# A change to a kernel

A Trainium2 kernel in raw Bass. Each change is traced through the code before it is run; then its result is given, and at the end why.

## The inputs

From the reference program:

~~~python
kernel_name = 'mk_sandwich_d1_jaxref_r8_2ba04a'
_drawn_inputs = setup_inputs
def setup_inputs(seed: int=0):
    np.random.seed(seed)
    _w = jnp.asarray
    def _L0_attn_setup():
        import jax, jax.numpy as jnp
        import numpy as np
        DIM = 512
        N_HEADS = 32
        N_KV_HEADS = 8
        HEAD_DIM = DIM // N_HEADS
        N_REP = N_HEADS // N_KV_HEADS
        THETA = 10000.0
        B, S = (4, 128)
        def _rope_cos_sin(seq_len):
            freqs = 1.0 / THETA ** (jnp.arange(0, HEAD_DIM, 2, dtype=jnp.float32) / HEAD_DIM)
            t = jnp.arange(seq_len, dtype=jnp.float32)
            ang = jnp.outer(t, freqs)
            return (jnp.cos(ang), jnp.sin(ang))
        def _apply_rope(x, cos, sin):
            xr = x[..., 0::2]
            xi = x[..., 1::2]
            c = cos[None, :, None, :]
            s = sin[None, :, None, :]
            out_r = xr * c - xi * s
            out_i = xr * s + xi * c
            return jnp.stack([out_r, out_i], axis=-1).reshape(x.shape)
        key = jax.random.key(seed)
        ks = jax.random.split(key, 5)
        sc = 1.0 / np.sqrt(DIM).astype(np.float32)
        x = jax.random.normal(ks[0], (B, S, DIM), jnp.float32)
        wq = jax.random.normal(ks[1], (DIM, N_HEADS * HEAD_DIM), jnp.float32) * sc
        wk = jax.random.normal(ks[2], (DIM, N_KV_HEADS * HEAD_DIM), jnp.float32) * sc
        wv = jax.random.normal(ks[3], (DIM, N_KV_HEADS * HEAD_DIM), jnp.float32) * sc
        wo = jax.random.normal(ks[4], (N_HEADS * HEAD_DIM, DIM), jnp.float32) * sc
        return {'x': x, 'wq': wq, 'wk': wk, 'wv': wv, 'wo': wo}
    _L0_attn_in = _L0_attn_setup()
    def _L0_ffn_setup():
        import jax, jax.numpy as jnp
        import numpy as np
        BATCH, TOK, DIM, OUT = (4, 256, 512, 512)
        E, R, TOP_K = (8, 16, 2)
        SCALING = 16.0 / R
        key = jax.random.key(seed)
        ks = jax.random.split(key, 6)
        return {'x': jax.random.normal(ks[0], (BATCH, TOK, DIM), dtype=jnp.float32), 'W_base': jax.random.normal(ks[1], (OUT, DIM), dtype=jnp.float32) / np.sqrt(DIM), 'b_base': jax.random.normal(ks[2], (OUT,), dtype=jnp.float32) * 0.01, 'W_gate': jax.random.normal(ks[3], (E, DIM), dtype=jnp.float32) * 0.01, 'A': jax.random.normal(ks[4], (E, R, DIM), dtype=jnp.float32) / np.sqrt(DIM), 'B': jax.random.normal(ks[5], (OUT, OUT // OUT * R * 0 + R), dtype=jnp.float32)[None].repeat(E, 0) * 0.0 + jax.random.normal(ks[5], (E, OUT, R), dtype=jnp.float32) * 0.02}
    _L0_ffn_in = _L0_ffn_setup()
    _d = {'L0_attn_x': _L0_attn_in['x'], 'L0_attn_wq': _L0_attn_in['wq'], 'L0_attn_wk': _L0_attn_in['wk'], 'L0_attn_wv': _L0_attn_in['wv'], 'L0_attn_wo': _L0_attn_in['wo'], 'L0_ffn_W_base': _L0_ffn_in['W_base'], 'L0_ffn_b_base': _L0_ffn_in['b_base'], 'L0_ffn_W_gate': _L0_ffn_in['W_gate'], 'L0_ffn_A': _L0_ffn_in['A'], 'L0_ffn_B': _L0_ffn_in['B']}
    _x0 = _d['L0_attn_x']
    _d['L0_attn_x'] = jax.random.normal(jax.random.fold_in(jax.random.key(seed), 1), (4, 256, 512), dtype=_x0.dtype)
    del _x0
    return _d
def setup_inputs(seed=0):
    import zlib
    import numpy as np
    out = dict(_drawn_inputs(seed))
    spreads = {}
    factors = {'L0_ffn_b_base': 8.0}
    for name, (base, spread) in spreads.items():
        noise = np.random.default_rng([zlib.crc32(name.encode()), seed]).standard_normal(out[name].shape)
        drawn = base * np.exp(spread * noise) if base else spread * noise
        out[name] = jnp.asarray(drawn.astype(out[name].dtype))
    for name, factor in factors.items():
        out[name] = (out[name] * factor).astype(out[name].dtype)
    return out
~~~

## The kernel

This version passes the check below. Parts that the changes do not touch are left out, as marked.

~~~python
import math
from contextlib import ExitStack
import numpy as np
import concourse.bass as bass
from concourse import mybir
F32 = mybir.dt.float32
F32R = mybir.dt.float32r
BF16 = mybir.dt.bfloat16
U32 = mybir.dt.uint32
ALU = mybir.AluOpType
ACT = mybir.ActivationFunctionType
AX = mybir.AxisListType
P = 128
BATCH, SEQ, DIM = 4, 256, 512
HEADS, KV_HEADS, HEAD_DIM = 32, 8, 16
REP = HEADS // KV_HEADS
FREQS = HEAD_DIM // 2
EXPERTS, RANK = 8, 16
EPS = 1e-5
TOKENS = BATCH * SEQ
TILES = TOKENS // P
KC = DIM // P
HALF = TOKENS // 2
GROUP_KV = 4
GROUP_HEADS = GROUP_KV * REP
GROUPS = BATCH * KV_HEADS // GROUP_KV
UNITS = BATCH * KV_HEADS
PARTS = 3
MAX_PARTS = 2
RUNS = ((0, 3), (3, 2), (5, 1))
TERMS = 6
SROWS = TERMS * HEAD_DIM
TROWS = SROWS + MAX_PARTS
RING = 5
PRING = 8
ST_LAG = 9
MAX_LAG = 6
PV_LAG = 14
STEPS = 4 * (GROUPS - 1) + PV_LAG + 3
MAX_STEP = {4 * gi + MAX_LAG - (gi == GROUPS - 1): gi for gi in range(GROUPS)}
LOADS = {7: 4, 15: 5, 18: 6, 22: 7}
VECTOR_OUT = 5
EARLY = {UNITS + ST_LAG - 1: 0, STEPS - 2: 1}
EARLY_OUT = {UNITS + 3: 0, UNITS + ST_LAG: 1}
VECTOR_ATTN = {UNITS: 0, UNITS + 4: 1}
SPREADS = {21: (0,), 25: (1,), UNITS + 1: (2, 3), 37: (4,), 41: (5,), 45: (6,), 49: (7,)}
POWER_TILE = 2
ROPE_3 = {0: 1, 1: 2}
MATMULS_4 = (1, 1, 1, 1, 1)
ROTATE_4, SPLIT_HIGH_4, SPLIT_MIDDLE_4, WRITE_4 = 5, 10, 12, 14
SPLIT_WEIGHTS = {15 + j: j for j in range(8)}
CAT = DIM + EXPERTS * RANK + EXPERTS
CATH = CAT // 2
YB = DIM - CATH
MASKED = -(2.0 ** 127)
def build(nc, x, wq, wk, wv, wo, wcat, lora_b, bias, tables, ident, maskq, iota, out):
    ctx = ExitStack()
    with ctx:
        place = {}
        def sb(name, shape, dt=F32):
            place[name] = nc.sbuf_base
            return ctx.enter_context(nc.sbuf_tensor(name, shape, dt))
        def over(name, shape, region, column):
            return nc.alloc_sbuf_tensor_at(name, shape, F32R, offset=place[region] + 4 * column)
        def sem(name):
            return ctx.enter_context(nc.semaphore(name))
# ... lines 67 to 71 left out
        tab_sb = region_c[:, 3072:4096].rearrange("p (a n) -> p a n", a=4)
        parts = region_c[:, 4096:7168].bitcast(BF16).rearrange("p (a i s n) -> p a i s n", a=2, i=2, s=PARTS)
# ... lines 74 to 89 left out
        kst = sb("kst", [P, RING, GROUP_KV, SEQ], BF16)
# ... lines 91 to 114 left out
        rope_t = region_a[:, 4096:8192].rearrange("p (a b n) -> p a b n", a=2, b=4)
        rot = region_a[:, 8192:10240].rearrange("p (a b n) -> p a b n", a=2, b=2)
        resid = region_a[:, 10240:12288].rearrange("p (a b n) -> p a b n", a=2, b=2)
        probs = region_a[:, :].rearrange("p (u a n) -> p u a n", u=PRING, a=3)
        region_b = sb("region_b", [P, RING * 2048])
        qst = region_b[:, :].bitcast(BF16).rearrange("p (s h n) -> p s h n", s=RING, h=GROUP_HEADS)
# ... lines 121 to 129 left out
        out_sb = region_b[:, 5632:6656].rearrange("p (a n) -> p a n", a=2)
        ps = ctx.enter_context(nc.psum_tensor("ps", [P, 8, 512], F32))
        q_scr = nc.dram_tensor("q_scr", [2, BATCH, PARTS * HEAD_DIM, GROUP_HEADS, SEQ], BF16, kind="Internal").ap()
        k_scr = nc.dram_tensor("k_scr", [2, SROWS, KV_HEADS, HALF], BF16, kind="Internal").ap()
        r_scr = nc.dram_tensor("r_scr", [GROUPS, 64, 64], F32, kind="Internal").ap()
        x_loaded = [sem(f"x_loaded{t}") for t in range(TILES)]
        ident_loaded = sem("ident_loaded")
# ... lines 137 to 151 left out
        proj_psum = sem("proj_psum")
        v_psum = sem("v_psum")
        v_ready = sem("v_ready")
        rope_mul = sem("rope_mul")
        rot_r = sem("rot_r")
        rot_i = sem("rot_i")
        part_h = sem("part_h")
        resid1 = [sem("resid1_r"), sem("resid1_i")]
        part_m = sem("part_m")
        part_l = [sem("part_l_r"), sem("part_l_i")]
        late_copied = sem("late_copied")
        late_multiplied = sem("late_multiplied")
        late_rotated = sem("late_rotated")
        late_left = sem("late_left")
        late_low = sem("late_low")
        scr_written = [sem(f"scr_written{i}") for i in range(5)]
        k_written = [sem(f"k_written{i}") for i in range(2)]
        qk_loaded = [sem(f"qk_loaded{i}") for i in range(RING)]
        s0_psum = sem("s0_psum")
        s12_psum = sem("s12_psum")
        s0_free = sem("s0_free")
# ... lines 173 to 215 left out
        SETS = [(0, 0), "K", (0, 1), (1, 0), (1, 1)]
        SET_BANKS = [(2, 3), (4, 5), (6, 7), (2, 3), (4, 5)]
        set_of = {s: i for i, s in enumerate(SETS)}
        WRITES_Q, WRITES_K = 16 * 2 * PARTS, 16 * 2 * len(RUNS)
        LOADS_QK = 16 * (len(RUNS) + 1)
        quarters = [(w[:, j, :], h[:, j, :], l[:, j, :]) for w, h, l in ((wo_sb, wo_h, wo_l), (wcat_sb, wcat_h, wcat_l))
                    for j in range(4)]
        def wait_o(engine, count):
            late = count - 2 * VECTOR_OUT
            engine.wait_ge(o_ready[late > 0], late if late > 0 else count)
        def copy_o(engine, copy, gi, qt):
            engine.wait_ge(o_psum, 2 * gi + qt + 1)
            if gi >= 2 and qt == 0:
                engine.wait_ge(den_loaded[(gi - 2) % 4], 16 * ((gi - 2) // 4 + 1))
                engine.wait_ge(num_loaded[(gi - 2) % 4], 64 * ((gi - 2) // 4 + 1))
            copy(o_sb[:, gi % 2, :, qt * P:(qt + 1) * P], ps[:, 6 + qt, :].rearrange("p (r n) -> p r n", r=REP))\
                .then_inc(o_ready[gi >= VECTOR_OUT], 1)
        def store_half(engine, half):
            t, cols = TILES - 1, slice(half * DIM // 2, (half + 1) * DIM // 2)
            engine.wait_ge(last_ready, half + 1)
            engine.dma_start(out[t * P:(t + 1) * P, cols], out_sb[:, t % 2, cols]).then_inc(last_stored[half], 16)
        block = ctx.enter_context(nc.Block())
        @block.sync
        def _(sp):
            sp.dma_start(x_sb[:, 0, :], x[0:P, :]).then_inc(x_loaded[0], 16)
# ... lines 241 to 256 left out
            def write_q(i):
                half, g = SETS[i]
                dst = q_scr[g, 2 * half:2 * half + 2].rearrange("b (s i f) h n -> s i (f h) b n", s=PARTS, i=2)
                for part in range(PARTS):
                    for ri in range(2):
                        if part == 0:
                            sp.wait_ge(part_h, 2 * i + 1 + ri)
                        elif part == 1:
                            sp.wait_ge(part_m, 2 * i + 1 + ri)
                        elif i == 4:
                            sp.wait_ge(late_low, ri + 1)
                        else:
                            sp.wait_ge(part_l[ri], i + 1)
                        sp.dma_start(dst[part, ri], parts[:, i % 2, ri, part, :].rearrange("p (b n) -> p b n", b=2))\
                            .then_inc(scr_written[i], 16)
            def write_k(part, half):
                i = set_of["K"]
                first, count = RUNS[part]
                dst = k_scr[half].rearrange("(s i f) h n -> i (f h) s n", s=TERMS, i=2)
                for ri in range(2):
                    if part == 0:
                        sp.wait_ge(part_h, 2 * i + 1 + ri)
                    elif part == 1:
                        sp.wait_ge(part_m, 2 * i + 1 + ri)
                    else:
                        sp.wait_ge(part_l[ri], i + 1)
                    rows = parts[half * 64:half * 64 + 64, i % 2, ri, part:part + 1, :]
                    sp.dma_start(dst[ri, :, first:first + count, :], rows.broadcast_to([64, count, HALF]))\
                        .then_inc(k_written[half], 16)
            def wait_ring(gi):
                if gi >= RING:
                    sp.wait_ge(t_psum, 2 * GROUP_KV * (gi - RING + 1))
                elif gi >= 2:
                    sp.wait_ge(xnt_psum, TILES)
            def load_q(gi):
                b, g = divmod(gi, 2)
                sp.wait_ge(scr_written[set_of[b // 2, g]], WRITES_Q)
                wait_ring(gi)
                for first, count in RUNS:
                    sp.dma_start(qst[first * HEAD_DIM:(first + count) * HEAD_DIM, gi % RING, :, :],
                                 q_scr[g, b, 0:count * HEAD_DIM, :, :]).then_inc(qk_loaded[gi % RING], 16)
            def load_k(gi):
                b, g = divmod(gi, 2)
                sp.wait_ge(k_written[b // 2], WRITES_K)
                wait_ring(gi)
                sp.dma_start(kst[0:SROWS, gi % RING, :, :],
                             k_scr[b // 2, :, g * GROUP_KV:(g + 1) * GROUP_KV, (b % 2) * SEQ:(b % 2 + 1) * SEQ])\
                    .then_inc(qk_loaded[gi % RING], 16)
            def stack_max(gi):
                sp.wait_ge(mrow_ready, gi + 1)
                for part in range(MAX_PARTS):
                    sp.dma_start(qst[SROWS + part:SROWS + part + 1, gi % RING, :, :],
                                 mrow[part * GROUP_HEADS:(part + 1) * GROUP_HEADS, gi % 2, :])\
                        .then_inc(mrow_stacked[gi % 2], 16)
# ... lines 311 to 321 left out
            def store_rden(gi):
                sp.wait_ge(rden_ready, gi + 1)
                sp.dma_start(r_scr[gi], rden_pk[64 * (gi % 2):64 * (gi % 2) + 64, :]).then_inc(rden_stored[gi % 2], 16)
            def spread_rden(gi):
# ... lines 326 to 330 left out
                sp.dma_start(rden_bc[64 * g:64 * g + 64, :],
                             src.unsqueeze(0).broadcast_to([HEAD_DIM, GROUP_KV, REP * SEQ])).then_inc(rden_loaded[gi % 4], 16)
            write_q(0)
            load_q(0)
            load_q(2)
            for part in range(PARTS):
                for half in range(2):
                    write_k(part, half)
            load_k(0)
            load_k(1)
            write_q(2)
            load_q(1)
            load_k(2)
            load_k(3)
            load_q(3)
# ... lines 346 to 369 left out
        def _(pool):
# ... lines 371 to 373 left out
            pool.wait_ge(pool_const, 2)
            pool.memset(v_aug[:, :, :, HEAD_DIM:HEAD_DIM + 1], 1.0).then_inc(pool_const, 1)
            pool.wait_ge(pool_const, 3)
            pool.memset(kst[SROWS:TROWS, :, :, :], 1.0).then_inc(pool_const, 1)
            pool.wait_ge(pool_const, 4)
            for i in range(len(SETS) - 1):
                a = i % 2
                pool.wait_ge(rope_mul, i + 1)
                if i >= 2:
                    pool.wait_ge(part_l[1], i - 1)
                    pool.wait_ge(part_h, 2 * (i - 2) + 2)
                pool.tensor_tensor(rot[:, a, 1, :], rope_t[:, a, 2, :], rope_t[:, a, 3, :], ALU.add).then_inc(rot_i, 1)
                pool.wait_ge(rot_i, i + 1)
                pool.wait_ge(part_h, 2 * i + 2)
                pool.tensor_tensor(resid[:, a, 1, :], rot[:, a, 1, :], parts[:, a, 1, 0, :], ALU.subtract)\
                    .then_inc(resid1[1], 1)
                pool.wait_ge(resid1[1], i + 1)
                pool.wait_ge(part_m, 2 * i + 2)
                pool.tensor_tensor(parts[:, a, 1, 2, :], resid[:, a, 1, :], parts[:, a, 1, 1, :], ALU.subtract)\
                    .then_inc(part_l[1], 1)
            def rotate_late():
                cos, sin = (tab_sb[:, j, :].unsqueeze(1).broadcast_to([P, 2, SEQ]) for j in range(2))
                re, im = (late_set[:, i, :].rearrange("p (b n) -> p b n", b=2) for i in range(2))
                pool.wait_ge(late_copied, 2)
                for j, (val, table) in enumerate(((re, cos), (im, sin), (re, sin), (im, cos))):
                    pool.tensor_tensor(late_mul[:, j, :].rearrange("p (b n) -> p b n", b=2), val, table, ALU.mult)\
                        .then_inc(late_multiplied, 1)
                for i, op in enumerate((ALU.subtract, ALU.add)):
                    pool.wait_ge(late_multiplied, 2 * i + 2)
                    pool.tensor_tensor(late_rot[:, i, :], late_mul[:, 2 * i, :], late_mul[:, 2 * i + 1, :], op)\
                        .then_inc(late_rotated, 1)
# ... lines 405 to 421 left out
            def attn_low_part(b):
                pool.wait_ge(attn_high, b + 1)
                pool.wait_ge(attn_low, b)
                pool.tensor_tensor(attn_l[:, b, :], attn_t[:, b, :], attn_h[:, b % 2, :].bitcast(F32), ALU.subtract)\
                    .then_inc(attn_low, 1)
# ... lines 427 to 478 left out
        def _(act):
            act.wait_ge(pool_const, 1)
            def bring_table(k, t):
                nc.scalar.activation(unused[:, k, t:t + 1], eps_sb[:, 0:1], (ACT.Exp, ACT.Sqrt)[k])
            bring_table(1, TILES)
            def sqrt(k, t):
                act.wait_ge(var_ready[k], t + 1)
                nc.scalar.activation(std[:, k, t:t + 1], mv[:, k, t, 1:2], ACT.Sqrt, bias=eps_sb[:, 0:1])\
                    .then_inc(std_ready[k], 1)
            def copy_xnt(t):
                act.wait_ge(xnt_psum, t + 1)
                nc.scalar.copy(xn_t[:, :, t * P:(t + 1) * P], ps[:, t % 2, :].rearrange("p (c n) -> p c n", c=KC))\
                    .then_inc(xnt_ready, 1)
            def split_high(i):
                a = i % 2
                for ri, ready in enumerate((rot_r, rot_i)):
                    if i == 4:
                        act.wait_ge(late_rotated, ri + 1)
                    else:
                        act.wait_ge(ready, i + 1)
                    if i >= 2:
                        if SETS[i - 2] == "K":
                            act.wait_ge(k_written[0], WRITES_K)
                            act.wait_ge(k_written[1], WRITES_K)
                        else:
                            act.wait_ge(scr_written[i - 2], WRITES_Q)
                    nc.scalar.copy(parts[:, a, ri, 0, :], (late_rot if i == 4 else rot[:, a])[:, ri, :])\
                        .then_inc(part_h, 1)
            def split_middle(i):
                a = i % 2
                for ri in range(2):
                    if i == 4:
                        act.wait_ge(late_left, ri + 1)
                    else:
                        act.wait_ge(resid1[ri], i + 1)
                    nc.scalar.copy(parts[:, a, ri, 1, :], late_resid[ri] if i == 4 else resid[:, a, ri, :])\
                        .then_inc(part_m, 1)
            def copy_v(g):
                act.wait_ge(v_psum, g + 1)
                act.wait_ge(pool_const, 3)
                for i in range(4):
                    last = nc.scalar.copy(v_aug[:, 4 * g + i, :, 0:HEAD_DIM],
                                          ps[:, 6 + g, i * P:(i + 1) * P].rearrange("p (h d) -> p h d", d=HEAD_DIM))
                last.then_inc(v_ready, 1)
# ... lines 523 to 535 left out
            copy_v(1)
            for i in range(1, 4):
                split_high(i)
                split_middle(i)
            def normalise(k, t, dst, src, ready):
                nc.scalar.activation(dst, src, ACT.Identity, scale=rstd[:, k, t:t + 1],
                                     bias=nmr[:, k, t:t + 1]).then_inc(ready, 1)
            def attn_high_part(b):
                act.wait_ge(attn_ready, b + 1)
# ... lines 545 to 589 left out
            for n in range(STEPS):
                u = n - ST_LAG
                if 0 <= u < UNITS:
                    act.wait_ge(t_psum, 2 * u + 1)
                    if u == 0:
                        act.wait_ge(proj_psum, len(SETS))
                        act.wait_ge(v_psum, 2)
                    if u == 2:
                        act.wait_ge(rot_r, 4)
                        act.wait_ge(rot_i, 4)
                    if u == 5:
                        act.wait_ge(part_l[0], 4)
                        act.wait_ge(part_l[1], 4)
                    if u >= PRING:
                        act.wait_ge(o_psum, 2 * ((u - PRING) // 4 + 1))
                    nc.scalar.activation(probs[:, u % PRING, 0, :], ps[:, 3, :], ACT.Exp,
                                         scale=float(HEAD_DIM) ** -0.5).then_inc(exp_done, 1)
                    act.wait_ge(t_psum, 2 * u + 2)
                    nc.scalar.activation(probs[:, u % PRING, 1:3, :], ps[:, 4:6, :], ACT.Exp,
# ... lines 609 to 619 left out
                if n in SPLIT_WEIGHTS:
                    j = SPLIT_WEIGHTS[n]
                    if j == 0:
                        act.wait_ge(late_loaded, 80)
                    if j == 4:
                        act.wait_ge(scr_written[3], WRITES_Q)
                        act.wait_ge(scr_written[4], WRITES_Q)
                    whole, high, low = quarters[j]
                    nc.scalar.copy(high, whole).then_inc(weight_high, 1)
                if n == ROTATE_4:
                    act.wait_ge(proj_psum, len(SETS))
                    for i in range(2):
                        nc.scalar.copy(late_set[:, i, :], ps[:, SET_BANKS[4][i], :]).then_inc(late_copied, 1)
                if n == SPLIT_HIGH_4:
                    split_high(4)
# ... lines 635 to 644 left out
        def _(dve):
            chained = [0]
            def link(*instructions):
                for ins in instructions:
                    ins.then_inc(dve_chain, 1)
                chained[0] += len(instructions)
                dve.wait_ge(dve_chain, chained[0])
            def ln_stats(k, t, src):
                link(nc.vector.bn_stats(stats[:, k, t, :], src))
                nc.vector.bn_aggr(mv[:, k, t, :], stats[:, k, t, :]).then_inc(var_ready[k], 1)
# ... lines 655 to 662 left out
            def ln_apply(k, t, dst, src):
                return nc.vector.tensor_scalar(dst, src, mv[:, k, t, 0:1], rstd[:, k, t:t + 1],
                                               ALU.subtract, ALU.mult)
            def input_norm(t):
                ln_scale(0, t)
                ln_apply(0, t, xn_sb[:, t, :], x_sb[:, t, :]).then_inc(xn_ready, 1)
# ... lines 669 to 677 left out
            nc.vector.tensor_copy(mask_bf[:, :, :], mask_f[:, :].unsqueeze(1).broadcast_to([P, REP, P]))\
                .then_inc(bf_const, 1)
            dve.wait_ge(tab_loaded, 16)
            def rope(i, step):
                a = i % 2
                if step == 0:
                    tab = 2 if SETS[i] == "K" else 0
                    cos, sin = (tab_sb[:, tab + j, :].unsqueeze(1).broadcast_to([P, 2, SEQ]) for j in range(2))
                    re, im = (ps[:, bank, :].rearrange("p (b n) -> p b n", b=2) for bank in SET_BANKS[i])
                    dve.wait_ge(proj_psum, i + 1)
                    if i >= 2:
                        dve.wait_ge(rot_r, i - 1)
                        dve.wait_ge(rot_i, i - 1)
                    for j, (val, table) in enumerate(((re, cos), (im, sin), (re, sin), (im, cos))):
                        last = nc.vector.tensor_tensor(rope_t[:, a, j, :].rearrange("p (b n) -> p b n", b=2), val,
                                                       table, ALU.mult)
                    last.then_inc(rope_mul, 1)
                elif step == 1:
                    dve.wait_ge(rope_mul, i + 1)
                    if i >= 2:
                        dve.wait_ge(part_l[0], i - 1)
                    nc.vector.tensor_tensor(rot[:, a, 0, :], rope_t[:, a, 0, :], rope_t[:, a, 1, :], ALU.subtract)\
                        .then_inc(rot_r, 1)
                    dve.wait_ge(part_h, 2 * i + 1)
                    nc.vector.tensor_tensor(resid[:, a, 0, :], rot[:, a, 0, :], parts[:, a, 0, 0, :], ALU.subtract)\
                        .then_inc(resid1[0], 1)
                else:
                    dve.wait_ge(resid1[0], i + 1)
                    dve.wait_ge(part_m, 2 * i + 1)
                    nc.vector.tensor_tensor(parts[:, a, 0, 2, :], resid[:, a, 0, :], parts[:, a, 0, 1, :],
                                            ALU.subtract).then_inc(part_l[0], 1)
            for i in range(3):
                for step in range(3):
                    rope(i, step)
            rope(3, 0)
            def invert(gi):
                rows = slice(64 * (gi % 2), 64 * (gi % 2) + 64)
                dve.wait_ge(den_loaded[gi % 4], 16 * (gi // 4 + 1))
                if gi >= 2:
                    dve.wait_ge(rden_stored[gi % 2], 16 * (gi // 2))
                nc.vector.reciprocal(rden_pk[rows, :], den_pk[rows, :]).then_inc(rden_ready, 1)
            def divide_and_split(b):
                for g in range(2):
# ... lines 721 to 816 left out
            for n in range(STEPS):
# ... lines 818 to 827 left out
                if k == 0 and 1 <= gi <= GROUPS:
# ... lines 829 to 832 left out
                        dve.wait_ge(mt_psum, gi - 1)
                    link(nc.vector.tensor_copy(high, full))
                    nc.vector.tensor_tensor(low, full, high, ALU.subtract).then_inc(nmax_split, 1)
                if n in ROPE_3:
                    rope(3, ROPE_3[n])
                gi, r = divmod(n - PV_LAG, 4)
                if r in (0, 2) and VECTOR_OUT <= gi < GROUPS:
                    copy_o(dve, nc.vector.tensor_copy, gi, r // 2)
# ... lines 841 to 853 left out
        def _(pe):
# ... lines 855 to 863 left out
            def project(i, first=0, count=2 * KC):
                if i >= 3:
                    pe.wait_ge(rope_mul, i - 2)
                if SETS[i] == "K":
                    pe.wait_ge(wk_loaded, 16)
                    pe.wait_ge(xnt_ready, TILES)
                    for ri in range(2):
                        for c in range(KC):
                            for half in range(2):
                                last = nc.tensor.matmul(ps[64 * half:64 * half + 64, SET_BANKS[i][ri], :],
                                                        wk_sb[:, c, 64 * ri:64 * ri + 64],
                                                        xn_t[:, c, half * HALF:(half + 1) * HALF],
                                                        start=(c == 0), stop=(c == KC - 1))
                else:
                    half, g = SETS[i]
                    pe.wait_ge(wq_loaded[g], 16)
                    if i == 2:
                        pe.wait_ge(v_ready, 2)
                    pe.wait_ge(xnt_ready, 4 * half + 4)
                    for m in range(first, first + count):
                        ri, c = divmod(m, KC)
                        col = (2 * g + ri) * P
                        last = nc.tensor.matmul(ps[:, SET_BANKS[i][ri], :], wq_sb[:, c, col:col + P],
                                                xn_t[:, c, half * HALF:(half + 1) * HALF],
                                                start=(c == 0), stop=(c == KC - 1))
                if first + count == 2 * KC:
                    last.then_inc(proj_psum, 1)
            def project_v(t):
                pe.wait_ge(wv_loaded, 16)
                pe.wait_ge(xnt_ready, t + 1)
                for c in range(KC):
                    last = nc.tensor.matmul(ps[:, 6 + t // 4, (t % 4) * P:(t % 4 + 1) * P],
                                            xn_t[:, c, t * P:(t + 1) * P], wv_sb[:, c, :],
                                            start=(c == 0), stop=(c == KC - 1))
                if t % 4 == 3:
                    last.then_inc(v_psum, 1)
            def turn_and_project_v(first):
                for t in range(first, first + 4):
                    turn_x(t)
                    if t > first:
                        project_v(t - 1)
                project_v(first + 3)
            turn_and_project_v(0)
            project(0)
            turn_and_project_v(4)
            for i in range(1, 4):
                project(i)
            project(4, 0, 2 * KC - sum(MATMULS_4))
            def scores(n):
                gi, k = divmod(n, GROUP_KV)
                slot = gi % RING
                if k == 0:
                    pe.wait_ge(qk_loaded[slot], LOADS_QK * (gi // RING + 1))
                if n == 0:
                    pe.wait_ge(bf_const, 2)
                    pe.wait_ge(v_ready, 2)
                    pe.wait_ge(rope_mul, 4)
                    pe.wait_ge(pool_const, 4)
                else:
                    pe.wait_ge(s0_free, n)
                gj, r = divmod(n - MAX_LAG - 1, 4)
                if r == 0 and 0 <= gj < GROUPS:
                    pe.wait_ge(mrow_ready, gj + 1)
                nc.tensor.matmul(ps[:, 0, :], ident_bf[:, :], mask_bf[:, :, :].rearrange("p r k -> p (r k)"),
                                 start=True, stop=False, skip_group_check=True)
                for r in range(REP):
                    h = k * REP + r
                    last = nc.tensor.matmul(ps[:, 0, r * P:(r + 1) * P], qst[0:SROWS, slot, h, 0:P],
                                            kst[0:SROWS, slot, k, 0:P], start=False, stop=(r == REP - 1),
                                            skip_group_check=True)
                last.then_inc(s0_psum, 1)
            def scores_more(n):
                gi, k = divmod(n, GROUP_KV)
                slot = gi % RING
                if n >= 1:
                    pe.wait_ge(s12_free, n)
                nc.tensor.matmul(ps[:, 2, :], ident_bf[:, :], mask_bf[:, :, :].rearrange("p r k -> p (r k)"),
                                 start=True, stop=False, skip_group_check=True)
                for r in range(REP):
                    h = k * REP + r
# ... lines 944 to 955 left out
            def scores_t(u):
# ... lines 957 to 959 left out
                    pe.wait_ge(mrow_stacked[gi % 2], 16 * MAX_PARTS * (gi // 2 + 1))
                if u == 0:
                    pe.wait_ge(late_copied, 2)
                for j, (kt, qt) in enumerate(((0, 0), (0, 1), (1, 1))):
                    if u >= 1 and j < 2:
                        pe.wait_ge(exp_done, 2 * u - 1 + j)
                    last = nc.tensor.matmul(ps[:, 3 + j, :], kst[0:TROWS, slot, k, kt * P:(kt + 1) * P],
# ... lines 967 to 1091 left out
def kernel(L0_attn_x, L0_attn_wq, L0_attn_wk, L0_attn_wv, L0_attn_wo, L0_ffn_W_base, L0_ffn_b_base, L0_ffn_W_gate,
# ... lines 1093 to 1095 left out
    def arr(a):
        return np.asarray(a)
# ... lines 1098 to 1104 left out
    arrays = {
# ... lines 1106 to 1108 left out
        "iota": np.tile(np.arange(EXPERTS, dtype=np.float32), (P, 1)),
# ... lines 1110 to 1112 left out
    args = [nc.dram_tensor(n, a.shape, mybir.dt.from_np(a.dtype), kind="ExternalInput").ap() for n, a in arrays.items()]
    out = nc.dram_tensor("out", [TOKENS, DIM], F32, kind="ExternalOutput").ap()
# ... lines 1115 to 1118 left out
~~~

## The check

Each version is built for the chip and then run in the instruction-level simulator with its race detector on. The run must end, and the outputs must be finite and agree with the reference within bounds. A version can fail by a data race, a semaphore race, a deadlock, NaN or inf, wrong values, a read of memory that it has not written, or a refusal by the build. The simulator fills memory that was never written with NaN and refuses most reads of bytes that still belong to an earlier tile.

## Change 1, to the kernel above

~~~diff
--- before.py
+++ after.py
@@ -45,8 +45,7 @@
 VECTOR_ATTN = {UNITS: 0, UNITS + 4: 1}
 SPREADS = {21: (0,), 25: (1,), UNITS + 1: (2, 3), 37: (4,), 41: (5,), 45: (6,), 49: (7,)}
 POWER_TILE = 2
-ROPE_3 = {0: 1, 1: 2}
-MATMULS_4 = (1, 1, 1, 1, 1)
+MATMULS_4 = (2, 2, 2, 1, 1)
 ROTATE_4, SPLIT_HIGH_4, SPLIT_MIDDLE_4, WRITE_4 = 5, 10, 12, 14
 SPLIT_WEIGHTS = {15 + j: j for j in range(8)}
 CAT = DIM + EXPERTS * RANK + EXPERTS
@@ -130,7 +129,7 @@
         out_sb = region_b[:, 5632:6656].rearrange("p (a n) -> p a n", a=2)
         ps = ctx.enter_context(nc.psum_tensor("ps", [P, 8, 512], F32))
         q_scr = nc.dram_tensor("q_scr", [2, BATCH, PARTS * HEAD_DIM, GROUP_HEADS, SEQ], BF16, kind="Internal").ap()
-        k_scr = nc.dram_tensor("k_scr", [2, SROWS, KV_HEADS, HALF], BF16, kind="Internal").ap()
+        k_scr = nc.dram_tensor("k_scr", [BATCH, PARTS, HEAD_DIM, KV_HEADS, SEQ], BF16, kind="Internal").ap()
         r_scr = nc.dram_tensor("r_scr", [GROUPS, 64, 64], F32, kind="Internal").ap()
         x_loaded = [sem(f"x_loaded{t}") for t in range(TILES)]
         ident_loaded = sem("ident_loaded")
@@ -152,6 +151,7 @@
         proj_psum = sem("proj_psum")
         v_psum = sem("v_psum")
         v_ready = sem("v_ready")
+        real_mul = sem("real_mul")
         rope_mul = sem("rope_mul")
         rot_r = sem("rot_r")
         rot_i = sem("rot_i")
@@ -166,6 +166,7 @@
         late_low = sem("late_low")
         scr_written = [sem(f"scr_written{i}") for i in range(5)]
         k_written = [sem(f"k_written{i}") for i in range(2)]
+        second_half = sem("second_half")
         qk_loaded = [sem(f"qk_loaded{i}") for i in range(RING)]
         s0_psum = sem("s0_psum")
         s12_psum = sem("s12_psum")
@@ -216,8 +217,8 @@
         SETS = [(0, 0), "K", (0, 1), (1, 0), (1, 1)]
         SET_BANKS = [(2, 3), (4, 5), (6, 7), (2, 3), (4, 5)]
         set_of = {s: i for i, s in enumerate(SETS)}
-        WRITES_Q, WRITES_K = 16 * 2 * PARTS, 16 * 2 * len(RUNS)
-        LOADS_QK = 16 * (len(RUNS) + 1)
+        WRITES = 16 * 2 * PARTS
+        LOADS_QK = 16 * 2 * len(RUNS)
         quarters = [(w[:, j, :], h[:, j, :], l[:, j, :]) for w, h, l in ((wo_sb, wo_h, wo_l), (wcat_sb, wcat_h, wcat_l))
                     for j in range(4)]
         def wait_o(engine, count):
@@ -234,6 +235,18 @@
             t, cols = TILES - 1, slice(half * DIM // 2, (half + 1) * DIM // 2)
             engine.wait_ge(last_ready, half + 1)
             engine.dma_start(out[t * P:(t + 1) * P, cols], out_sb[:, t % 2, cols]).then_inc(last_stored[half], 16)
+        def write_k(engine, part, half):
+            i = set_of["K"]
+            dst = k_scr[2 * half:2 * half + 2, part].rearrange("b (i f) h n -> i (f h) b n", i=2)
+            for ri in range(2):
+                if part == 0:
+                    engine.wait_ge(part_h, 2 * i + 1 + ri)
+                elif part == 1:
+                    engine.wait_ge(part_m, 2 * i + 1 + ri)
+                else:
+                    engine.wait_ge(part_l[ri], i + 1)
+                rows = parts[64 * half:64 * half + 64, i % 2, ri, part, :].rearrange("p (b n) -> p b n", b=2)
+                engine.dma_start(dst[ri], rows).then_inc(k_written[half], 16)
         block = ctx.enter_context(nc.Block())
         @block.sync
         def _(sp):
@@ -269,39 +282,27 @@
                             sp.wait_ge(part_l[ri], i + 1)
                         sp.dma_start(dst[part, ri], parts[:, i % 2, ri, part, :].rearrange("p (b n) -> p b n", b=2))\
                             .then_inc(scr_written[i], 16)
-            def write_k(part, half):
-                i = set_of["K"]
-                first, count = RUNS[part]
-                dst = k_scr[half].rearrange("(s i f) h n -> i (f h) s n", s=TERMS, i=2)
-                for ri in range(2):
-                    if part == 0:
-                        sp.wait_ge(part_h, 2 * i + 1 + ri)
-                    elif part == 1:
-                        sp.wait_ge(part_m, 2 * i + 1 + ri)
-                    else:
-                        sp.wait_ge(part_l[ri], i + 1)
-                    rows = parts[half * 64:half * 64 + 64, i % 2, ri, part:part + 1, :]
-                    sp.dma_start(dst[ri, :, first:first + count, :], rows.broadcast_to([64, count, HALF]))\
-                        .then_inc(k_written[half], 16)
             def wait_ring(gi):
                 if gi >= RING:
                     sp.wait_ge(t_psum, 2 * GROUP_KV * (gi - RING + 1))
                 elif gi >= 2:
                     sp.wait_ge(xnt_psum, TILES)
-            def load_q(gi):
+            def load_q(gi, heads=slice(0, GROUP_HEADS), loaded=None):
                 b, g = divmod(gi, 2)
-                sp.wait_ge(scr_written[set_of[b // 2, g]], WRITES_Q)
+                sp.wait_ge(scr_written[set_of[b // 2, g]], WRITES)
                 wait_ring(gi)
                 for first, count in RUNS:
-                    sp.dma_start(qst[first * HEAD_DIM:(first + count) * HEAD_DIM, gi % RING, :, :],
-                                 q_scr[g, b, 0:count * HEAD_DIM, :, :]).then_inc(qk_loaded[gi % RING], 16)
+                    sp.dma_start(qst[first * HEAD_DIM:(first + count) * HEAD_DIM, gi % RING, heads, :],
+                                 q_scr[g, b, 0:count * HEAD_DIM, heads, :]).then_inc(loaded or qk_loaded[gi % RING], 16)
             def load_k(gi):
                 b, g = divmod(gi, 2)
-                sp.wait_ge(k_written[b // 2], WRITES_K)
+                sp.wait_ge(k_written[b // 2], WRITES)
                 wait_ring(gi)
-                sp.dma_start(kst[0:SROWS, gi % RING, :, :],
-                             k_scr[b // 2, :, g * GROUP_KV:(g + 1) * GROUP_KV, (b % 2) * SEQ:(b % 2 + 1) * SEQ])\
-                    .then_inc(qk_loaded[gi % RING], 16)
+                for part, (first, count) in enumerate(RUNS):
+                    rows = k_scr[b, part, :, g * GROUP_KV:(g + 1) * GROUP_KV, :].rearrange("r h n -> r (h n)")
+                    sp.dma_start(kst[first * HEAD_DIM:(first + count) * HEAD_DIM, gi % RING, :, :],
+                                 rows.unsqueeze(0).broadcast_to([count, HEAD_DIM, GROUP_KV * SEQ]))\
+                        .then_inc(qk_loaded[gi % RING], 16)
             def stack_max(gi):
                 sp.wait_ge(mrow_ready, gi + 1)
                 for part in range(MAX_PARTS):
@@ -334,12 +335,12 @@
             load_q(0)
             load_q(2)
             for part in range(PARTS):
-                for half in range(2):
-                    write_k(part, half)
+                write_k(sp, part, 0)
             load_k(0)
             load_k(1)
             write_q(2)
-            load_q(1)
+            load_q(1, slice(0, GROUP_HEADS // 2))
+            load_q(1, slice(GROUP_HEADS // 2, GROUP_HEADS), second_half)
             load_k(2)
             load_k(3)
             load_q(3)
@@ -376,21 +377,28 @@
             pool.wait_ge(pool_const, 3)
             pool.memset(kst[SROWS:TROWS, :, :, :], 1.0).then_inc(pool_const, 1)
             pool.wait_ge(pool_const, 4)
-            for i in range(len(SETS) - 1):
+            for i in (0, 2, 3):
                 a = i % 2
+                halves = (1,) if i < 3 else (0, 1)
                 pool.wait_ge(rope_mul, i + 1)
                 if i >= 2:
                     pool.wait_ge(part_l[1], i - 1)
                     pool.wait_ge(part_h, 2 * (i - 2) + 2)
+                if i == 3:
+                    pool.wait_ge(part_l[0], i - 1)
+                    pool.tensor_tensor(rot[:, a, 0, :], rope_t[:, a, 0, :], rope_t[:, a, 1, :], ALU.subtract)\
+                        .then_inc(rot_r, 1)
                 pool.tensor_tensor(rot[:, a, 1, :], rope_t[:, a, 2, :], rope_t[:, a, 3, :], ALU.add).then_inc(rot_i, 1)
-                pool.wait_ge(rot_i, i + 1)
-                pool.wait_ge(part_h, 2 * i + 2)
-                pool.tensor_tensor(resid[:, a, 1, :], rot[:, a, 1, :], parts[:, a, 1, 0, :], ALU.subtract)\
-                    .then_inc(resid1[1], 1)
-                pool.wait_ge(resid1[1], i + 1)
-                pool.wait_ge(part_m, 2 * i + 2)
-                pool.tensor_tensor(parts[:, a, 1, 2, :], resid[:, a, 1, :], parts[:, a, 1, 1, :], ALU.subtract)\
-                    .then_inc(part_l[1], 1)
+                for ri in halves:
+                    pool.wait_ge((rot_r, rot_i)[ri], i + 1)
+                    pool.wait_ge(part_h, 2 * i + 1 + ri)
+                    pool.tensor_tensor(resid[:, a, ri, :], rot[:, a, ri, :], parts[:, a, ri, 0, :], ALU.subtract)\
+                        .then_inc(resid1[ri], 1)
+                for ri in halves:
+                    pool.wait_ge(resid1[ri], i + 1)
+                    pool.wait_ge(part_m, 2 * i + 1 + ri)
+                    pool.tensor_tensor(parts[:, a, ri, 2, :], resid[:, a, ri, :], parts[:, a, ri, 1, :], ALU.subtract)\
+                        .then_inc(part_l[ri], 1)
             def rotate_late():
                 cos, sin = (tab_sb[:, j, :].unsqueeze(1).broadcast_to([P, 2, SEQ]) for j in range(2))
                 re, im = (late_set[:, i, :].rearrange("p (b n) -> p b n", b=2) for i in range(2))
@@ -498,10 +506,10 @@
                         act.wait_ge(ready, i + 1)
                     if i >= 2:
                         if SETS[i - 2] == "K":
-                            act.wait_ge(k_written[0], WRITES_K)
-                            act.wait_ge(k_written[1], WRITES_K)
+                            act.wait_ge(k_written[0], WRITES)
+                            act.wait_ge(k_written[1], WRITES)
                         else:
-                            act.wait_ge(scr_written[i - 2], WRITES_Q)
+                            act.wait_ge(scr_written[i - 2], WRITES)
                     nc.scalar.copy(parts[:, a, ri, 0, :], (late_rot if i == 4 else rot[:, a])[:, ri, :])\
                         .then_inc(part_h, 1)
             def split_middle(i):
@@ -536,7 +544,12 @@
             copy_v(1)
             for i in range(1, 4):
                 split_high(i)
+                if SETS[i] == "K":
+                    write_k(act, 0, 1)
                 split_middle(i)
+                if SETS[i] == "K":
+                    write_k(act, 1, 1)
+                    write_k(act, 2, 1)
             def normalise(k, t, dst, src, ready):
                 nc.scalar.activation(dst, src, ACT.Identity, scale=rstd[:, k, t:t + 1],
                                      bias=nmr[:, k, t:t + 1]).then_inc(ready, 1)
@@ -592,7 +605,7 @@
                 if 0 <= u < UNITS:
                     act.wait_ge(t_psum, 2 * u + 1)
                     if u == 0:
-                        act.wait_ge(proj_psum, len(SETS))
+                        act.wait_ge(proj_psum, 2 * len(SETS))
                         act.wait_ge(v_psum, 2)
                     if u == 2:
                         act.wait_ge(rot_r, 4)
@@ -622,12 +635,12 @@
                     if j == 0:
                         act.wait_ge(late_loaded, 80)
                     if j == 4:
-                        act.wait_ge(scr_written[3], WRITES_Q)
-                        act.wait_ge(scr_written[4], WRITES_Q)
+                        act.wait_ge(scr_written[3], WRITES)
+                        act.wait_ge(scr_written[4], WRITES)
                     whole, high, low = quarters[j]
                     nc.scalar.copy(high, whole).then_inc(weight_high, 1)
                 if n == ROTATE_4:
-                    act.wait_ge(proj_psum, len(SETS))
+                    act.wait_ge(proj_psum, 2 * len(SETS))
                     for i in range(2):
                         nc.scalar.copy(late_set[:, i, :], ps[:, SET_BANKS[4][i], :]).then_inc(late_copied, 1)
                 if n == SPLIT_HIGH_4:
@@ -678,38 +691,51 @@
             nc.vector.tensor_copy(mask_bf[:, :, :], mask_f[:, :].unsqueeze(1).broadcast_to([P, REP, P]))\
                 .then_inc(bf_const, 1)
             dve.wait_ge(tab_loaded, 16)
-            def rope(i, step):
+            def rope_real(i):
+                if i >= 2:
+                    dve.wait_ge(rot_r, i - 1)
+                    dve.wait_ge(rot_i, i - 1)
+                rope_products(i, 0).then_inc(real_mul, 1)
+            def rope_products(i, ri):
+                a, tab = i % 2, 2 if SETS[i] == "K" else 0
+                cos, sin = (tab_sb[:, tab + j, :].unsqueeze(1).broadcast_to([P, 2, SEQ]) for j in range(2))
+                val = ps[:, SET_BANKS[i][ri], :].rearrange("p (b n) -> p b n", b=2)
+                dve.wait_ge(proj_psum, 2 * i + ri + 1)
+                for j, table in ((0, cos), (2, sin)) if ri == 0 else ((1, sin), (3, cos)):
+                    last = nc.vector.tensor_tensor(rope_t[:, a, j, :].rearrange("p (b n) -> p b n", b=2), val, table,
+                                                   ALU.mult)
+                return last
+            def rope_sum(i, ri):
                 a = i % 2
-                if step == 0:
-                    tab = 2 if SETS[i] == "K" else 0
-                    cos, sin = (tab_sb[:, tab + j, :].unsqueeze(1).broadcast_to([P, 2, SEQ]) for j in range(2))
-                    re, im = (ps[:, bank, :].rearrange("p (b n) -> p b n", b=2) for bank in SET_BANKS[i])
-                    dve.wait_ge(proj_psum, i + 1)
-                    if i >= 2:
-                        dve.wait_ge(rot_r, i - 1)
-                        dve.wait_ge(rot_i, i - 1)
-                    for j, (val, table) in enumerate(((re, cos), (im, sin), (re, sin), (im, cos))):
-                        last = nc.vector.tensor_tensor(rope_t[:, a, j, :].rearrange("p (b n) -> p b n", b=2), val,
-                                                       table, ALU.mult)
-                    last.then_inc(rope_mul, 1)
-                elif step == 1:
+                if i >= 2:
+                    dve.wait_ge(part_l[ri], i - 1)
+                nc.vector.tensor_tensor(rot[:, a, ri, :], rope_t[:, a, 2 * ri, :], rope_t[:, a, 2 * ri + 1, :],
+                                        ALU.add if ri else ALU.subtract).then_inc((rot_r, rot_i)[ri], 1)
+            def rope_left(i, ri):
+                a = i % 2
+                dve.wait_ge((rot_r, rot_i)[ri], i + 1)
+                dve.wait_ge(part_h, 2 * i + 1 + ri)
+                nc.vector.tensor_tensor(resid[:, a, ri, :], rot[:, a, ri, :], parts[:, a, ri, 0, :], ALU.subtract)\
+                    .then_inc(resid1[ri], 1)
+            def rope_low(i, ri):
+                a = i % 2
+                dve.wait_ge(resid1[ri], i + 1)
+                dve.wait_ge(part_m, 2 * i + 1 + ri)
+                nc.vector.tensor_tensor(parts[:, a, ri, 2, :], resid[:, a, ri, :], parts[:, a, ri, 1, :],
+                                        ALU.subtract).then_inc(part_l[ri], 1)
+            for i in range(3):
+                rope_real(i)
+                rope_products(i, 1).then_inc(rope_mul, 1)
+                for ri in (0, 1) if SETS[i] == "K" else (0,):
                     dve.wait_ge(rope_mul, i + 1)
-                    if i >= 2:
-                        dve.wait_ge(part_l[0], i - 1)
-                    nc.vector.tensor_tensor(rot[:, a, 0, :], rope_t[:, a, 0, :], rope_t[:, a, 1, :], ALU.subtract)\
-                        .then_inc(rot_r, 1)
-                    dve.wait_ge(part_h, 2 * i + 1)
-                    nc.vector.tensor_tensor(resid[:, a, 0, :], rot[:, a, 0, :], parts[:, a, 0, 0, :], ALU.subtract)\
-                        .then_inc(resid1[0], 1)
-                else:
-                    dve.wait_ge(resid1[0], i + 1)
-                    dve.wait_ge(part_m, 2 * i + 1)
-                    nc.vector.tensor_tensor(parts[:, a, 0, 2, :], resid[:, a, 0, :], parts[:, a, 0, 1, :],
-                                            ALU.subtract).then_inc(part_l[0], 1)
-            for i in range(3):
-                for step in range(3):
-                    rope(i, step)
-            rope(3, 0)
+                    rope_sum(i, ri)
+                for ri in (0, 1) if SETS[i] == "K" else (0,):
+                    rope_left(i, ri)
+                if i == 2:
+                    rope_real(3)
+                for ri in (0, 1) if SETS[i] == "K" else (0,):
+                    rope_low(i, ri)
+            rope_products(3, 1).then_inc(rope_mul, 1)
             def invert(gi):
                 rows = slice(64 * (gi % 2), 64 * (gi % 2) + 64)
                 dve.wait_ge(den_loaded[gi % 4], 16 * (gi // 4 + 1))
@@ -833,8 +859,6 @@
                         dve.wait_ge(mt_psum, gi - 1)
                     link(nc.vector.tensor_copy(high, full))
                     nc.vector.tensor_tensor(low, full, high, ALU.subtract).then_inc(nmax_split, 1)
-                if n in ROPE_3:
-                    rope(3, ROPE_3[n])
                 gi, r = divmod(n - PV_LAG, 4)
                 if r in (0, 2) and VECTOR_OUT <= gi < GROUPS:
                     copy_o(dve, nc.vector.tensor_copy, gi, r // 2)
@@ -874,6 +898,7 @@
                                                         wk_sb[:, c, 64 * ri:64 * ri + 64],
                                                         xn_t[:, c, half * HALF:(half + 1) * HALF],
                                                         start=(c == 0), stop=(c == KC - 1))
+                        last.then_inc(proj_psum, 1)
                 else:
                     half, g = SETS[i]
                     pe.wait_ge(wq_loaded[g], 16)
@@ -886,8 +911,8 @@
                         last = nc.tensor.matmul(ps[:, SET_BANKS[i][ri], :], wq_sb[:, c, col:col + P],
                                                 xn_t[:, c, half * HALF:(half + 1) * HALF],
                                                 start=(c == 0), stop=(c == KC - 1))
-                if first + count == 2 * KC:
-                    last.then_inc(proj_psum, 1)
+                        if c == KC - 1:
+                            last.then_inc(proj_psum, 1)
             def project_v(t):
                 pe.wait_ge(wv_loaded, 16)
                 pe.wait_ge(xnt_ready, t + 1)
@@ -908,16 +933,17 @@
             turn_and_project_v(4)
             for i in range(1, 4):
                 project(i)
-            project(4, 0, 2 * KC - sum(MATMULS_4))
             def scores(n):
                 gi, k = divmod(n, GROUP_KV)
                 slot = gi % RING
                 if k == 0:
                     pe.wait_ge(qk_loaded[slot], LOADS_QK * (gi // RING + 1))
+                if n == GROUP_KV + GROUP_KV // 2:
+                    pe.wait_ge(second_half, 16 * len(RUNS))
                 if n == 0:
                     pe.wait_ge(bf_const, 2)
                     pe.wait_ge(v_ready, 2)
-                    pe.wait_ge(rope_mul, 4)
+                    pe.wait_ge(rope_mul, 3)
                     pe.wait_ge(pool_const, 4)
                 else:
                     pe.wait_ge(s0_free, n)
@@ -937,6 +963,8 @@
                 slot = gi % RING
                 if n >= 1:
                     pe.wait_ge(s12_free, n)
+                else:
+                    pe.wait_ge(real_mul, 4)
                 nc.tensor.matmul(ps[:, 2, :], ident_bf[:, :], mask_bf[:, :, :].rearrange("p r k -> p (r k)"),
                                  start=True, stop=False, skip_group_check=True)
                 for r in range(REP):
@@ -960,6 +988,7 @@
                     pe.wait_ge(mrow_stacked[gi % 2], 16 * MAX_PARTS * (gi // 2 + 1))
                 if u == 0:
                     pe.wait_ge(late_copied, 2)
+                    pe.wait_ge(rope_mul, 4)
                 for j, (kt, qt) in enumerate(((0, 0), (0, 1), (1, 1))):
                     if u >= 1 and j < 2:
                         pe.wait_ge(exp_done, 2 * u - 1 + j)
~~~

### Trace

1. The diff, hunk by hunk.
- Constants: `ROPE_3` goes; `MATMULS_4` becomes (2, 2, 2, 1, 1).
- `k_scr` becomes [4, 3, 16, 8, 256]; `real_mul` and `second_half` are new semaphores.
- `WRITES` = 96 and `LOADS_QK` = 96.
- `write_k` is shared by SP (half 0) and ACT (half 1).
- `load_q` takes heads and a semaphore; `load_k` becomes three broadcast loads.
- Pool loop: sets 0, 2, 3; set 3 does both halves; K leaves Pool.
- ACT: K half-1 writes; `proj_psum` waits become 10.
- DVE: rope is cut into products, sum, left and low. K does both halves on DVE, so `rot_i`, `resid1[1]` and `part_l[1]` gain DVE as an incrementer.
- PE: `proj_psum` rises twice per set; `project(4, ...)` leaves the prologue; waits on `rope_mul`, `real_mul` and `second_half` change.

2. `proj_psum`. A Q set increments at c == 3 of each ri, and K increments after each ri's loops. Set i therefore ends at 2i+2, and `rope_products` waits for `2 * i + ri + 1`: set 0 gives 1 and 2, set 3 gives 7 and 8. ACT waits for 10 at `ROTATE_4` = 5. The five `MATMULS_4` entries sum to 8 = 2·KC, so removing the old call `project(4, 0, 3)` fits, provided that the loop which places these matmuls (left out) computes its offset from that sum. Totals agree.

3. PSUM banks. Could bank 2 be overwritten while DVE reads set 3? `scores_more(0)` writes bank 2 after `real_mul` >= 4, and `rope_real(3)` is the fourth increment. Bank 3 (set 3 imaginary) is first written in the printed `scores_t(0)`, behind `pe.wait_ge(rope_mul, 4)`. Set 2's banks 6 and 7 are covered by `rope_mul` >= 3 in `scores(0)`. Set 4 writes banks 4 and 5 after `rope_mul` >= 2, when K has been read. Those lines close it.

4. K layout. `dst[ri]` is [64, 2, 256] and `rows` is [64, 2, 256], with f and h mergeable (f steps 8·256, h steps 256). `load_k` takes [16, 4·256] and repeats it count times for count·16 partitions: 3, 2, 1 give 48, 32, 16 rows, 96 in all. The parts per run match the old `first:first + count`. Source [count, 16, 1024] against destination [16·count, 4, 256] has equal counts; `spread_rden` already pairs a 64-row 2-D destination with a 3-D source. Each K half receives 3·2·16 = 96 = `WRITES`.

5. Load counts. Three q loads and three k loads give 96. For gi = 1 the first-half heads 0..7 increment `qk_loaded[1]` and the second-half three increment `second_half` to 48. `scores(6)` waits for 48; it uses k = 2, heads 8..11. Steps 4 and 5 use heads 0..7. The slot's reuse at gi = 6 waits on `t_psum`, which PE raises later than that wait. Closed.

6. Pool set 3. Are its increments of `rot_r`, `resid1[0]` and `part_l[0]` ordered behind DVE's set 2? Pool waits `rope_mul` >= 4, and `rope_products(3, 1)` is issued by DVE after `rope_low(2, 0)`, which carries the third `part_l[0]` increment. Pool also waits `part_l[0]` >= 2 before writing `rot`. `split_high(3)` waits both `k_written` at 96 before overwriting K's parts. Ordered.

7. Now K's imaginary half on DVE. `rot_i`: Pool makes 1 for set 0, DVE makes 2 for K. Could DVE's come first and release ACT's `split_high(0)` at `rot_i` >= 1? DVE reaches K only after `rope_low(0, 0)`, which needs `part_m` >= 1. ACT raises that in `split_middle(0)`, after `split_high(0)` has copied ri = 1 under the `rot_i` wait (the call order for set 0 is left out, but loop sets use it). DVE's increment therefore follows Pool's.

8. `resid1[1]`: Pool makes 1, DVE's `rope_left(1, 1)` makes 2. DVE first waits `part_h` >= 4, that is ACT's `split_high(1)`, which follows `split_middle(0)`, which waited for `resid1[1]` >= 1. This pair is ordered too.

9. `part_l[1]`: Pool's last instruction for set 0 gives 1, DVE's `rope_low(1, 1)` gives 2. What must DVE see first? `dve.wait_ge(resid1[ri], i + 1)` (2) and `dve.wait_ge(part_m, 2 * i + 1 + ri)` (4). `part_m` 4 comes from ACT's `split_middle(1)`, which needs `resid1[1]` >= 2, and before it ACT needs `rot_i`, `part_h` and v. Pool's low subtraction of set 0 starts after `part_m` >= 2 and increments only `part_l[1]`. Who waits for that first increment? SP in `write_q(0)`: `sp.wait_ge(part_l[ri], i + 1)` with ri = 1, value 1; and Pool itself at i = 2.

10. Does any path run from that to DVE's increment? `rope_sum` waits on `part_l[ri]` only for `i >= 2`, so K skips it. `rope_real(1)` skips its waits. `split_high(1)` has no `scr_written` wait, as i = 1. ACT's `write_k(act, 0, 1)` waits only on its own `part_h`. PE's `project(1)` depends on `wk_loaded`, `xnt_ready` and nothing from Pool's loop. Nothing in the printed lines orders the two.

11. Consequence. The engines run unsynchronised except through semaphores, as the Trainium skill's architecture overview states. If Pool is late, DVE's K increment alone makes `part_l[1]` = 1, and SP sends `parts[:, 0, 1, 2, :]` before Pool has written it. In the old code only Pool incremented `part_l[1]`, in set order, so value 1 always meant set 0. Now SP's wait for 1 can be met by either engine. In expected time Pool's single subtraction ends well before DVE's long K chain, so the values may well be right; the missing order remains.

12. Later counts of `part_l[1]`: Pool's set 2 waits `rope_mul` >= 3, behind DVE's K low, so value 3 is ordered. ACT's and SP's K writes wait for 2, which needs both increments. Only the wait for 1 is exposed.

13. Deadlock. ACT blocks in `write_k(act, 2, 1)` on `part_l` >= 2; DVE's `rope_low(1, ·)` needs only `part_m` 3 and 4, already issued. `scores(0)` waits `rope_mul` 3, reached without it. No cycle.

14. Weighing: banks, counts and shapes hold. The one unclosed place is `part_l[1]`, where Pool's set-0 increment and DVE's K increment are unordered against SP's wait for 1. A detector that looks at ordering, not at timing, is expected to report a semaphore race there; a data race on `parts` is the same fault in a schedule less likely to occur.

Verdict before the run: it fails with a semaphore race (chance of passing: 24 in 100).

### Result

The version failed with a semaphore race.

~~~text
SemaphoreRace: DVE (I-1163) increments semaphore 146:part_l_i from 1 to 2 and is not ordered after SP (I-91)'s wait for it >= 1, which can be met by Pool (I-373) (incremented it to 1) and also by this update: on hardware the wait may pass after either.
~~~

## Trying a fix

Steps 9 to 11 found it. `part_l[1]` is semaphore 146: Pool (I-373) raises it to 1 for set 0, DVE (I-1163) raises it to 2 in `rope_low(1, 1)`, and SP (I-91) waits for 1 in `write_q(0)`. DVE needs a wait for Pool's increment before making its own.

~~~diff
--- before.py
+++ after.py
@@ -720,4 +720,6 @@
             def rope_low(i, ri):
                 a = i % 2
+                if SETS[i] == "K":
+                    dve.wait_ge(part_l[ri], i)
                 dve.wait_ge(resid1[ri], i + 1)
                 dve.wait_ge(part_m, 2 * i + 1 + ri)
~~~

Before its own K increment, DVE can see `part_l[1]` >= 1 only from Pool, so the update comes after the one increment that SP's wait counts. Pool's set 0 needs only `rope_mul`, `part_h` and `part_m` of set 0, so no cycle arises. `rot_i` and `resid1[1]` are already ordered through ACT, and Pool's set 3 through `rope_mul` >= 4. The left-out loop that places `MATMULS_4` and a fault hidden behind this one remain the risk. Chance of passing: 80 in 100.

The patched version passed the check.

The run confirms that ordering DVE's increment after Pool's cures the fault; the patched version was not run on a chip. It keeps the change but makes DVE's K low step wait for Pool's set 0; for `ri` = 0 that wait is met by DVE itself. "needs only `rope_mul`, `part_h` and `part_m` of set 0" is false as written: Pool also waits on `pool_const`, `rot_i` and `resid1[1]`. Pool itself raises the last two for set 0, and `pool_const` is waited for before the loop, so they add no wait for DVE's K step. By the printed code the same wait in `rope_sum` would give the same order; it was not run.

## Why change 1 failed

A wait for a count must not be one that another, unordered increment could also meet. An increment beyond that count is safe when it is ordered after the wait, or after the increments that the wait counted; the message shows the case with neither. Before the change Pool alone raised `part_l[1]`, in set order.

A chip could be harmed: engines run in parallel and synchronise only through semaphores (the Trainium skill, architecture overview). Pool being late enough was not run.

The trace in hindsight. The forecast before the run was right, and steps 9 to 11 decided it. A slip in step 13: `rope_low(1, ·)` "needs only `part_m` 3 and 4"; it also waits `dve.wait_ge(resid1[ri], i + 1)`, that is 2, raised by the `rope_left` calls before it, so no deadlock follows. Step 7 relied on a left-out call order for set 0, and said so; step 8 uses the same order. Step 2 left the placing of the `MATMULS_4` work to unprinted lines; the patched version leaves that constant unchanged and passes. The data race on `parts` that step 14 names is the same fault, and the patched version passes without it.

To carry over. When work that raises a counting semaphore is moved from one engine to another for some iterations, list every wait on each count and check that the new engine's increment cannot meet a wait meant for the old engine's.
